# A change to a kernel

A Trainium2 kernel in raw Bass. Each change is traced through the code before it is run; then its result is given, and at the end why.

## The inputs

From the reference program:

~~~python
kernel_name = 'mk_gnn_ffn_d2_gnn_r32_28da9c'
~~~

The reference program's inputs, by name, type and shape:

~~~text
x: float32 [256, 512]
src: int32 [4352]
dst: int32 [4352]
edge_attr_128: float32 [4352, 128]
L0_gnn_W: float32 [512, 512]
L0_gnn_b: float32 [512]
L0_gnn_diffusion_weights: float32 [4]
L0_ffn_gw1: float32 [512, 256]
L0_ffn_gb1: float32 [256]
L0_ffn_gw2: float32 [256, 8]
L0_ffn_gb2: float32 [8]
L0_ffn_we1: float32 [8, 512, 1024]
L0_ffn_be1: float32 [8, 1024]
L0_ffn_we2: float32 [8, 1024, 512]
L0_ffn_be2: float32 [8, 512]
L1_gnn_W1: float32 [512, 640]
L1_gnn_b1: float32 [512]
L1_gnn_W2: float32 [512, 512]
L1_gnn_b2: float32 [512]
L1_gnn_W_ih: float32 [1536, 512]
L1_gnn_W_hh: float32 [1536, 512]
L1_gnn_b_ih: float32 [1536]
L1_gnn_b_hh: float32 [1536]
L1_gnn_gamma: float32 [512]
L1_gnn_beta: float32 [512]
L1_gnn_run_mean: float32 [512]
L1_gnn_run_var: float32 [512]
L1_ffn_router_w: float32 [512, 8]
L1_ffn_router_b: float32 [8]
L1_ffn_Wi: float32 [8, 512, 2048]
L1_ffn_Wh: float32 [8, 512, 2048]
L1_ffn_b: float32 [8, 2048]
L1_ffn_Wo: float32 [8, 512, 512]
L1_ffn_bo: float32 [8, 512]
~~~

## The kernel

This version passes the check below. Parts that the changes do not touch are left out, as marked.

~~~python
import numpy as np
import concourse.bass as bass
from concourse import mybir
from contextlib import ExitStack
P = 128
T = 256
NT = T // P
D = 512
KB = D // P
E = 8
LOW = 32
MORE = 2 * T // (P + 1)
EDGES = 4352
ET = EDGES // P
C = 512
EPS = 1e-5
RAW = 4
SPL = 4
# ... lines 19 to 32 left out
def moe_order(layer, n_in, n_out):
    order = []
    for step in range(E + 1):
        if step < E:
            order += [(layer, "in", step, c) for c in range(n_in)]
# ... lines 38 to 43 left out
GNN_ORDER = [("gnn", "W1")] + [("gnn", "Whh", g) for g in range(3)] + [("gnn", "W2")] \
    + [("gnn", "Wih", g) for g in range(3)]
ORDER = [("L0", "W")] + FFN_ORDER + GNN_ORDER + LSTM_ORDER
CHUNK = {key: n for n, key in enumerate(ORDER)}
def moe_store(layer, n_in):
    return [(layer, "in", e, c) if c < n_in else (layer, "out", e, c - n_in)
            for e in range(E) for c in range(EC)]
STORE = [("L0", "W")] + moe_store("ffn", FFN_IN) + GNN_ORDER + moe_store("lstm", LSTM_IN)
PLACE = {key: n for n, key in enumerate(STORE)}
def build(nc, A, out, node_rows):
# ... lines 54 to 59 left out
    with ctx:
# ... lines 61 to 65 left out
        whi = [sb(f"whi{i}", [P, KB, C], f32r) for i in range(SPL)]
        wlo = [sb(f"wlo{i}", [P, KB, C], f32r) for i in range(SPL)]
        x = sb("x", [P, NT, D])
        xn = sb("xn", [P, NT, D])
# ... lines 70 to 165 left out
        with ExitStack() as st:
            g1_xT_hi = sb("g1_xT_hi", [P, NT, KB, P], f32r, st)
            g1_xT_lo = sb("g1_xT_lo", [P, NT, KB, P], f32r, st)
            A_sb = sb("A_sb", [P, NT, D], f32, st)
            gh = sb("gh", [P, NT, 3, D], f32, st)
# ... lines 171 to 174 left out
            gsel = sb("gsel", [P, 3, P], f32r, st)
# ... lines 176 to 189 left out
            with ExitStack() as st2:
# ... lines 191 to 195 left out
                rz = sb("rz", [P, NT, 3, D], f32, st2)
            edge_space = sb("edge_space", [P, 40 * 256], f32, st)
            w1e = sb("w1e", [P, D], f32, st)
            g2s = sb("g2s", [P, D], f32, st)
            g2b = sb("g2b", [P, D], f32, st)
# ... lines 201 to 206 left out
        B = [ctx.enter_context(nc.psum_tensor(f"bank{i}", [P, C], f32)) for i in range(8)]
# ... lines 208 to 255 left out
        def both_tiles(eng, n, first_tile, value, chunk):
            if n == 0:
                eng.wait_ge(first_tile, value)
            else:
                eng.wait_ge(chunk_used, chunk + 1)
        class Run:
            def __init__(self, name, layer):
                self.layer = layer
                self.n_in, self.n_out = (FFN_IN, FFN_OUT) if layer == 0 else (LSTM_IN, LSTM_OUT)
# ... lines 265 to 281 left out
                self.base = CHUNK[self.order[0]]
# ... lines 283 to 286 left out
            def chunk(self, kind, e, c):
                if e >= E:
                    return self.end + EC * (e - E) + (c if kind == "in" else self.n_in + c)
                return self.base + self.at[(self.tag, kind, e, c)]
            def used(self, q):
                return (chunk_used, q + 1) if q < self.end else (self.more_used, q - self.end + 1)
            def lo(self, q):
                return (lo_cut, q + 1) if q < self.end else (self.more_lo, q - self.end + 1)
            def gathers(self, e):
                return 2 * (e // 2 + 1) if e < E else e + 1
            def last_in(self, e):
                return self.chunk("in", e, self.n_in - 1)
            def last_out(self, e):
                return self.chunk("out", e, self.n_out - 1)
        ffn, lstm = Run("ffn", 0), Run("lstm", 1)
        gate = {n: sem(f"gate_{n}") for n in (
            "hid_ps", "hid_sb", "lg_ps", "shift", "exp", "d", "dexp", "mask", "pos_ps", "route", "turner", "zero",
            "combT", "more", "xn_cut", "par", "rows")}
        g0 = {n: sem(f"g0_{n}") for n in ("hot", "used", "cnt", "turn_ps", "adj", "h_ps", "xT_hi",
                                          "h", "h_hi", "h_lo", "wh", "u_ps", "ra", "ra_hi", "ra_lo",
                                          "sq_ps", "sq_hi", "sq_lo", "v", "v_hi", "v_lo", "ps")}
        more_chain = [sem("ffn_more_chain"), sem("lstm_more_chain")]
        g1 = {n: sem(f"g1_{n}") for n in (
# ... lines 310 to 316 stand in the diff
        block = ctx.enter_context(nc.Block())
        weights = A["weights"]
        @block.sync
        def _(sp):
            sp.dma_start(x[:, :, :], A["x"].rearrange("(n p) d -> p n d", p=P)).then_inc(x_in, 16)
            def load(n, former_cut, arrived, source):
                if former_cut:
                    sp.wait_ge(*former_cut)
                sp.dma_start(raw[n % RAW][:, :, :], source).then_inc(arrived, 16)
            def main(keys):
                for key in keys:
                    n = CHUNK[key]
                    load(n, (lo_cut, n - RAW + 1) if n >= RAW else None, raw_in[n % RAW],
                         weights[PLACE[key], :, :, :])
            def more(run):
                sp.wait_ge(gate["more"], run.layer + 1)
                table = more_i[run.layer]
                number = sp.value_load(table[0:1, 0:1], min_val=0, max_val=MORE)
                for job in range(MORE):
                    with sp.If(number > job):
                        expert = sp.value_load(table[0:1, 1 + job:2 + job], min_val=0, max_val=E - 1)
                        for c in range(EC):
                            q = EC * job + c
                            first = PLACE[(run.tag, "in", 0, 0)] + c
                            load(run.end + q, run.lo(run.end + q - RAW), run.more_in[q % RAW],
                                 weights[bass.ds(expert * EC + first, 1), :, :, :]
# ... lines 343 to 367 left out
        def _(pool):
# ... lines 369 to 380 left out
            bn_link = Chain(pool, pool_chain)
# ... lines 382 to 389 left out
            def low_rows(nth):
                n = (2 if nth == 1 else 3) * C
                pool.wait_ge(gate["xn_cut"], 2 * nth)
                pool.tensor_tensor(b_rows[LOW:LOW + E, 0:n], b_raw[LOW:LOW + E, 0:n],
                                   b_rows[LOW:LOW + E, 0:n].bitcast(f32), ALU.subtract).then_inc(gate["rows"], 1)
# ... lines 395 to 403 left out
            for dst, name in ((g2v, "run_var"), (b1, "b1"), (g2s, "gamma"),
                              (g2b, "beta"), (g2m, "run_mean")):
# ... lines 406 to 414 left out
            pool.wait_ge(gate["rows"], 1)
            bn_link(pool.tensor_scalar(g2v[:, :], g2v[:, :], EPS, None, ALU.add))
            bn_link(pool.tensor_tensor(g2v[:, :], g2v[:, :], minus_half[:, 0:1].to_broadcast([P, D]), ALU.pow))
            bn_link(pool.tensor_tensor(g2s[:, :], g2s[:, :], g2v[:, :], ALU.mult))
            bn_link(pool.tensor_tensor(g2m[:, :], g2m[:, :], g2s[:, :], ALU.mult))
            bn_link(pool.tensor_tensor(g2b[:, :], g2b[:, :], g2m[:, :], ALU.subtract))
            root(2)
            for r in range(4):
                pool.dma_start(gb_raw[r:r + 1, :], A["L1_gnn_b_ih" if r % 2 == 0 else "L1_gnn_b_hh"]).then_inc(par3, 16)
            pool.memset(gb_rows[:, :].bitcast(f32), 0.0).then_inc(gate["zero"], 1)
            pool.iota(g1_it[:, :, :], [[0, 3], [0, P]], base=0, channel_multiplier=1,
                      allow_small_or_imprecise_dtypes=True).then_inc(gate["par"], 1)
            pool.wait_ge(xn_ok, 3 * NT)
            pool.indirect_dma_start(
                out=mp[:, SUMS - 1, :], out_offset=None, in_=A["x"],
                in_offset=bass.IndirectOffsetOnAxis(ap=src_i[:, 0:1], axis=0)).then_inc(g1["warm"], 16)
            for n in range(NT):
                pool.wait_ge(g1["a_sb"], n + 1)
                pool.dma_start(node_rows[n * P:(n + 1) * P, :], A_sb[:, n, :]).then_inc(g1["a_out"], 16)
            pool.wait_ge(g1["rows"], 2)
            pool.wait_ge(g1["a_out"], 16 * NT)
            for t in range(ET):
                if t >= GATH:
                    pool.wait_ge(g1["mp"], t - GATH + 1)
# ... lines 439 to 447 stand in the diff
        @block.scalar
        def _(act):
            act.dma_start(src_i[:, :], A["src"]).then_inc(src_in, 16)
            act.dma_start(dst_i[:, :], A["dst"]).then_inc(dst_in, 16)
            def cut_hi(n):
                act.wait_ge(raw_in[n % RAW], 16 * (n // RAW + 1))
                if n >= SPL:
                    act.wait_ge(chunk_used, n - SPL + 1)
                act.activation(whi[n % SPL][:, :, :], raw[n % RAW][:, :, :], ACT.Copy).then_inc(hi_cut, 1)
            def more_hi(run, q):
                act.wait_ge(run.more_in[(q - run.end) % RAW], 16 * ((q - run.end) // RAW + 1))
                act.wait_ge(*run.used(q - SPL))
                act.activation(whi[q % SPL][:, :, :], raw[q % RAW][:, :, :], ACT.Copy)\
                   .then_inc(run.more_hi, 1)
            done = [0]
            def cut_to(n):
                while done[0] < n:
                    cut_hi(done[0])
                    done[0] += 1
# ... lines 467 to 470 left out
            def experts(run):
                def cuts(upto):
                    cut_to(min(upto, run.base + len(run.order)))
# ... lines 474 to 482 left out
                def outputs(e):
                    act.wait_ge(*run.used(run.last_out(e)))
                    act.wait_ge(run.gt_sb, e + 1)
                    act.activation(y_hi[:, :], B[7][:, :], ACT.Copy,
                                   scale=wslot[:, e % 3:e % 3 + 1]).then_inc(run.y_cut, 1)
# ... lines 488 to 492 left out
                def results(e):
# ... lines 494 to 498 left out
                    for c, f in ((0, ACT.Sigmoid), (1, ACT.Tanh), (2, ACT.Sigmoid)):
# ... lines 500 to 505 left out
                def more_cuts(first, upto):
                    for q in range(max(first, run.end), upto):
# ... lines 508 to 544 left out
            cut_to(1)
# ... lines 546 to 548 left out
            cut_to(2)
# ... lines 550 to 555 left out
            for n in range(NT):
                act.activation(g0_wh[:, 0, n, :], g0_h[:, n, :], ACT.Copy, scale=g0_w[:, 2:3]).then_inc(g0["wh"], 1)
# ... lines 558 to 565 left out
            for n in range(NT):
                act.activation(g0_wh[:, 1, n, :], g0_h[:, n, :], ACT.Copy, scale=g0_w[:, 0:1]).then_inc(g0["wh"], 1)
            cut_to(4)
            def gating(nth):
                act.wait_ge(xn_ok, NT * (2 * nth - 1) + NT)
                xT_copy(2 * nth - 1, xnT)
                cut_to(SPL if nth == 1 else CHUNK[LSTM_ORDER[0]] + SPL)
                act.activation(xn_hi[:, :, :], xn[:, :, :], ACT.Copy).then_inc(gate["xn_cut"], 1)
# ... lines 574 to 576 left out
                if nth == 1:
# ... lines 578 to 583 left out
                    cut_to(SPL + 1)
# ... lines 585 to 588 left out
            first = CHUNK[("gnn", "W1")]
            cut_to(first + 2)
            for n in range(NT):
                act.wait_ge(xt_ps, 2 * NT + n + 1)
                act.activation(g1_xT_hi[:, n, :, :], quarters(B[5 - n]), ACT.Copy).then_inc(xt_sb, 1)
            act.wait_ge(par2, 16 * 7)
            act.activation(w1e_hi[:, :], w1e[:, :], ACT.Copy).then_inc(g1["w1e_hi"], 1)
            cut_to(first + 3)
            act.wait_ge(par3, 16 * 4)
            act.wait_ge(gate["zero"], 2)
            act.activation(gb_rows[0:4, :], gb_raw[:, :], ACT.Copy).then_inc(g1["rows"], 1)
            cut_to(first + SPL)
            def ea_cut(g):
                n = min(GRP, ET - g * GRP) * P
                act.wait_ge(ea_in[g % 3], 16 * (g // 3 + 1))
                if g >= 2:
                    act.wait_ge(g1["e_ps"], GRP * (g - 1))
                act.activation(ea_hi[:, g % 2, 0:n], ea[:, g % 3, 0:n], ACT.Copy).then_inc(g1["ea_hi"], 1)
            ea_cut(0)
            ea_cut(1)
# ... lines 609 to 619 stand in the diff
                    act.wait_ge(g1["sum_ps"], t - MSG + 1)
                act.activation(m_hi[:, t % MSG, :], mp[:, t % SUMS, :], ACT.Relu).then_inc(g1["m_hi"], 1)
                if t % GRP == 1 and t // GRP + 1 < NG and t >= GRP:
                    ea_cut(t // GRP + 1)
            act.wait_ge(g1["sum_ps"], ET)
            for b in range(2):
                act.activation(s1_hi[:, 2 * b:2 * b + 2, :], two_blocks(B[b]), ACT.Copy).then_inc(g1["s1_hi"], 1)
            cut_to(first + 2 * SPL - 1)
            gh_copy(2, 0)
            for b in range(2):
                act.wait_ge(g1["agg"], b + 1)
                act.activation(ag_hi[:, 2 * b:2 * b + 2, :], agg[:, 2 * b:2 * b + 2, :],
                               ACT.Copy).then_inc(g1["ag_hi"], 1)
            gh_copy(2, 1)
# ... lines 634 to 642 stand in the diff
            gating(2)
            experts(lstm)
        @block.vector
        def _(dve):
            link = Chain(dve, dve_chain)
            def cut_lo(n):
                dve.wait_ge(hi_cut, n + 1)
                dve.tensor_tensor(wlo[n % SPL][:, :, :], raw[n % RAW][:, :, :],
                                  whi[n % SPL][:, :, :].bitcast(f32), ALU.subtract).then_inc(lo_cut, 1)
            def more_lo(run, q):
                dve.wait_ge(run.more_hi, q - run.end + 1)
                dve.tensor_tensor(wlo[q % SPL][:, :, :], raw[q % RAW][:, :, :],
                                  whi[q % SPL][:, :, :].bitcast(f32), ALU.subtract).then_inc(run.more_lo, 1)
            done = [0]
            def cut_to(n):
                while done[0] < n:
                    cut_lo(done[0])
                    done[0] += 1
            def layernorm(layer, between=None):
# ... lines 662 to 667 left out
                dve.tensor_scalar(var_eps[:, :], mv[:, :, 1], EPS, None, ALU.add).then_inc(var_ok, 1)
# ... lines 669 to 671 left out
                for n in range(NT):
                    dve.tensor_scalar(xn[:, n, :], x[:, n, :], mv[:, n, 0:1], rstd[:, n:n + 1],
                                      ALU.subtract, ALU.mult).then_inc(xn_ok, 1)
# ... lines 675 to 684 left out
            def edge_hots(first, last):
                for t in range(first, last):
# ... lines 687 to 696 left out
            cut_to(1)
            for n in range(NT):
                dve.wait_ge(g0["xT_hi"], n + 1)
                dve.tensor_tensor(g0_xT_lo[:, n, :, :], quarters(B[5 - n]),
                                  g0_xT_hi[:, n, :, :].bitcast(f32), ALU.subtract).then_inc(xt_sb, 1)
            edge_hots(HOTS[2], HOTS[3])
            dve.wait_ge(par0, 32)
            for n in range(NT):
                both_tiles(dve, n, g0["h_ps"], 1, 0)
                dve.tensor_tensor(g0_h[:, n, :], B[2 + n][:, :], g0_b[:, :], ALU.add).then_inc(g0["h"], 1)
            dve.wait_ge(g0["turn_ps"], 1)
            dve.wait_ge(g0["cnt"], NT)
            for n in range(NT):
                ins = dve.tensor_tensor(g0_sum[:, n, :], B[6][:, n * T:(n + 1) * T], g0_cnt[:, n, :], ALU.add)
            link(ins)
            for n in range(NT):
                dve.scalar_tensor_tensor(out=g0_adj[:, n, :], in0=g0_sum[:, n, :], scalar=1.0,
                                         in1=eye2[:, n, :], op0=ALU.min, op1=ALU.add).then_inc(g0["adj"], 1)
            for n in range(NT):
                dve.wait_ge(g0["h_hi"], n + 1)
                dve.tensor_tensor(g0_h_lo[:, n, :], g0_h[:, n, :], g0_h_hi[:, n, :].bitcast(f32),
                                  ALU.subtract).then_inc(g0["h_lo"], 1)
            dve.wait_ge(g0["adj"], NT)
            link(dve.tensor_reduce(g0_rs[:, :], g0_adj[:, :, :].bitcast(f32), AX, ALU.add))
            link(dve.tensor_scalar(g0_rs[:, :], g0_rs[:, :], 1.0, None, ALU.max))
            link(dve.reciprocal(g0_rinv[:, :], g0_rs[:, :]))
            for n in range(NT):
                dve.tensor_scalar(g0_ra[:, n, :], g0_adj[:, n, :].bitcast(f32), g0_rinv[:, n:n + 1], None,
                                  ALU.mult).then_inc(g0["ra"], 1)
            for i, w in ((0, 3), (1, 1)):
                ins = dve.tensor_scalar(g0_rw[:, i, :], g0_rinv[:, :], g0_w[:, w:w + 1], None, ALU.mult)
            link(ins)
            for n in range(NT):
                dve.wait_ge(g0["ra_hi"], n + 1)
                dve.tensor_tensor(g0_ra_lo[:, n, :], g0_ra[:, n, :], g0_ra_hi[:, n, :].bitcast(f32),
                                  ALU.subtract).then_inc(g0["ra_lo"], 1)
            for n in range(NT):
                dve.wait_ge(g0["u_ps"], n + 1)
                dve.wait_ge(g0["wh"], n + 1)
                dve.scalar_tensor_tensor(out=g0_v[:, n, :], in0=B[2 + n][:, :], scalar=g0_rw[:, 0, n:n + 1],
                                         in1=g0_wh[:, 0, n, :], op0=ALU.mult, op1=ALU.add).then_inc(g0["v"], 1)
            for n in range(NT):
                dve.wait_ge(g0["v_hi"], n + 1)
                dve.tensor_tensor(g0_v_lo[:, n, :], g0_v[:, n, :], g0_v_hi[:, n, :].bitcast(f32),
                                  ALU.subtract).then_inc(g0["v_lo"], 1)
            dve.wait_ge(g0["sq_hi"], 1)
            dve.tensor_tensor(g0_sq_lo[:, :, :], squared(), g0_sq_hi[:, :, :].bitcast(f32),
                              ALU.subtract).then_inc(g0["sq_lo"], 1)
            for n in range(NT):
                dve.wait_ge(g0["wh"], NT + n + 1)
                ins = dve.scalar_tensor_tensor(out=g0_wh[:, 1, n, :], in0=B[2 + n][:, :],
                                               scalar=g0_rw[:, 1, n:n + 1], in1=g0_wh[:, 1, n, :],
                                               op0=ALU.mult, op1=ALU.add)
            link(ins)
            for n in range(NT):
                dve.wait_ge(g0["ps"], n + 1)
                link(dve.scalar_tensor_tensor(out=g0_h[:, n, :], in0=B[4 + n][:, :], scalar=g0_rinv[:, n:n + 1],
                                              in1=g0_wh[:, 1, n, :], op0=ALU.mult, op1=ALU.add))
                link(dve.scalar_tensor_tensor(out=x[:, n, :], in0=g0_h[:, n, :], scalar=0.0,
                                              in1=x[:, n, :], op0=ALU.max, op1=ALU.add))
            dve.tensor_reduce(deg[:, :], B[6][:, :].rearrange("p (n t) -> p n t", n=NT), AX, ALU.add)
# ... lines 758 to 763 left out
            def gating(nth):
# ... lines 765 to 771 left out
                dve.tensor_scalar(turner[:, :, P:TURN], iota_t[:, 0:2 * WJ].unsqueeze(1).to_broadcast([P, NT, 2 * WJ]),
                                  0.0, None, ALU.mult)
                cut_to(SPL if nth == 1 else CHUNK[LSTM_ORDER[0]] + 3)
                def low_tokens():
                    dve.wait_ge(gate["xn_cut"], 2 * nth - 1)
                    dve.tensor_tensor(xn_lo[:, :, :], xn[:, :, :], xn_hi[:, :, :].bitcast(f32), ALU.subtract)
# ... lines 778 to 781 left out
                ps = B[6][:, 0:NT * E].rearrange("p (n e) -> p n e", n=NT)
                link(dve.tensor_tensor(lg[:, :, :], ps, gb[:, nth - 1:nth, :].to_broadcast([P, NT, E]), ALU.add))
# ... lines 784 to 793 left out
                dve.tensor_tensor(mask[:, :, :], oh[:, :, 0, :], oh[:, :, 1, :], ALU.add)\
                   .then_inc(gate["mask"], 1)
                if nth == 1:
                    dve.tensor_tensor(low[:, :, 0:E], lg[:, :, :], top[:, :, 0:1].to_broadcast([P, NT, E]),
                                      ALU.subtract)
                    dve.tensor_tensor(low[:, :, E], top[:, :, 1], top[:, :, 0], ALU.subtract)\
                       .then_inc(gate["shift"], 1)
                else:
                    dve.tensor_tensor(tw[:, :, 0], top[:, :, 1], top[:, :, 0], ALU.subtract).then_inc(gate["d"], 1)
                dve.wait_ge(gate["mask"], nth)
                link(dve.tensor_scalar(penal[:, :, :], mask[:, :, :], -1000.0, 1000.0, ALU.mult, ALU.add))
# ... lines 805 to 807 left out
                ps = B[6][:, 32:32 + NT * E].rearrange("p (n e) -> p n e", n=NT)
                link(dve.tensor_tensor(posm[:, :, :], ps, penal[:, :, :], ALU.add))
                dve.tensor_scalar(over[:, :], B[6][:, 64:64 + E], float(P), None, ALU.is_gt).then_inc(gate["route"], 1)
            def expert_weights(nth):
                if nth == 1:
                    dve.wait_ge(gate["exp"], 1)
                    link(dve.tensor_reduce(red2[:, :], pr[:, :, 0:E], AX, ALU.add))
                    link(dve.reciprocal(red[:, :], red2[:, :]))
                    link(dve.tensor_scalar(tw[:, :, 1], pr[:, :, E], 1.0, None, ALU.subtract))
                    dve.tensor_tensor(tw[:, :, 0], tw[:, :, 1], red[:, :], ALU.mult).then_inc(gate["d"], 1)
                dve.wait_ge(gate["dexp"], nth)
                link(dve.tensor_scalar(tw[:, :, 2], tw[:, :, 1], 1.0, None, ALU.add))
                link(dve.reciprocal(tw[:, :, 2], tw[:, :, 2]))
                link(dve.tensor_tensor(tw[:, :, 3], tw[:, :, 1], tw[:, :, 2], ALU.mult))
                link(dve.tensor_tensor(oh[:, :, :, :], oh[:, :, :, :],
                                       tw[:, :, 2:4].unsqueeze(3).to_broadcast([P, NT, 2, E]), ALU.mult))
                link(dve.tensor_tensor(comb[:, :, :], oh[:, :, 0, :], oh[:, :, 1, :], ALU.add))
                link(dve.tensor_copy(turner[:, :, P:P + E], comb[:, :, :]))
                dve.tensor_tensor(turner[:, :, P + WJ:P + WJ + E], comb[:, :, :],
                                  turner[:, :, P:P + E].bitcast(f32), ALU.subtract).then_inc(gate["turner"], 1)
            def more_experts(nth):
                dve.wait_ge(gate["route"], nth)
                link(dve.tensor_tensor_scan(rank[:, :], tri[:, P:P + E], over[:, :], 0.0, ALU.mult, ALU.add))
                for job in range(MORE):
                    link(dve.scalar_tensor_tensor(out=picked[:, job, :], in0=rank[:, :], scalar=job + 1.0,
                                                  in1=over[:, :], op0=ALU.is_equal, op1=ALU.mult))
                    link(dve.tensor_tensor(prod[:, 0, :], picked[:, job, :], iota_t[:, 0:E], ALU.mult))
                    link(dve.tensor_reduce(ids[:, 1 + job:2 + job], prod[:, 0, :], AX, ALU.add))
# ... lines 836 to 838 left out
            def experts(run):
                more_link = Chain(dve, more_chain[run.layer])
                def cuts(upto):
                    cut_to(min(upto, run.base + len(run.order)))
# ... lines 843 to 851 left out
                def xe_two(e):
                    for half in range(2):
                        dve.wait_ge(run.xe_hi, e + half + 1)
                        ks = slice(half * KB // 2, (half + 1) * KB // 2)
                        dve.tensor_tensor(xe_lo[:, ks, :, :], halves(B[4 if half else 6]),
                                          xe_hi[:, ks, :, :].bitcast(f32), ALU.subtract).then_inc(run.xe_lo, 1)
                def xe_one(e):
                    dve.wait_ge(run.xe_hi, e + 1)
                    dve.tensor_tensor(xe_lo[:, :, e % 2, :], quarters(B[6]), xe_hi[:, :, e % 2, :].bitcast(f32),
                                      ALU.subtract).then_inc(run.xe_lo, 1)
                    turned_g(e)
                def turned_g(e):
# ... lines 864 to 866 left out
                    dve.tensor_reduce(wslot[:, e % 3:e % 3 + 1], turned[:, :, P + e:TURN:WJ],
                                      mybir.AxisListType.XY, ALU.add).then_inc(run.gt_sb, 1)
                def outputs(e):
                    dve.wait_ge(run.y_cut, 2 * e + 1)
                    dve.wait_ge(run.gt_sb, e + 1)
                    dve.scalar_tensor_tensor(out=y_lo[:, :], in0=B[7][:, :], scalar=wslot[:, e % 3:e % 3 + 1],
                                             in1=y_hi[:, :].bitcast(f32), op0=ALU.mult,
                                             op1=ALU.subtract).then_inc(run.y_cut, 1)
                def turned(e):
                    for b in range(run.banks_h):
                        dve.wait_ge(run.hT_hi, run.banks_h * e + b + 1)
                        dve.tensor_tensor(hT_lo[:, KB * b:KB * b + KB, :], quarters(B[5 - b]),
                                          hT_hi[:, KB * b:KB * b + KB, :].bitcast(f32),
                                          ALU.subtract).then_inc(run.hT_lo, 1)
                def results(e):
                    if run.layer == 1:
# ... lines 883 to 885 left out
                        dve.tensor_tensor(act3[:, 0, :], act3[:, 0, :], act3[:, 1, :], ALU.mult)\
# ... lines 887 to 890 left out
                        dve.tensor_tensor(act3[:, 2, :], act3[:, 2, :], act3[:, 1, :], ALU.mult)\
                           .then_inc(run.h_ok, 1)
                def more_cuts(first, upto):
                    for q in range(max(first, run.end), upto):
                        more_lo(run, q)
                def prepare(e):
                    job = e - E
                    for n in range(NT):
                        for i, table in enumerate((posm, comb)):
                            ins = dve.tensor_tensor(prod[:, NT * i + n, :], table[:, n, :],
                                                    picked[:, job, :], ALU.mult)
                    more_link(ins)
                    more_link(dve.tensor_reduce(more_pc[:, job, :], prod[:, :, :], AX, ALU.add))
                    weight = more_pc[:, job, NT:2 * NT]
                    more_link(dve.tensor_copy(turner[:, :, P + e], weight))
                    dve.tensor_tensor(turner[:, :, P + WJ + e], weight, turner[:, :, P + e].bitcast(f32),
                                      ALU.subtract)
                    expert = ids[:, 1 + job:2 + job]
                    dve.tensor_scalar(sel_m[:, 0:1], sel_v[:, 0:1], expert, None, ALU.is_equal)
                    more_link(dve.tensor_scalar(sel_m[:, 1:2], sel_v[:, 0:1], float(LOW), expert,
                                                ALU.subtract, ALU.is_equal))
# ... lines 912 to 968 left out
                for n in range(NT):
                    ins = dve.tensor_tensor(x[:, n, :], x[:, n, :], B[n][:, :], ALU.add)
# ... lines 971 to 978 left out
            for n in range(NT):
                ins = dve.tensor_scalar(A_sb[:, n, 0:T], eye2[:, n, :], deg[:, n:n + 1], None, ALU.mult)
            ins.then_inc(g1["deg_d"], 1)
            first = CHUNK[("gnn", "W1")]
            cut_to(first + 1)
            dve.wait_ge(xt_sb, 3 * NT)
            for n in range(NT):
                dve.tensor_tensor(g1_xT_lo[:, n, :, :], quarters(B[5 - n]),
                                  g1_xT_hi[:, n, :, :].bitcast(f32), ALU.subtract).then_inc(xt_sb, 1)
            cut_to(first + 2)
            dve.wait_ge(gate["par"], 2)
            link(dve.tensor_scalar(galpha[:, :], node_id[0:4, 0:1], 2.0, -1.0, ALU.is_ge, ALU.mult))
            for i, row in ((2, 0.0), (1, 1.0)):
                link(dve.tensor_scalar(g1_t[:, i, :], g1_it[:, i, :], row, None, ALU.is_equal))
                link(dve.scalar_tensor_tensor(out=gsel[:, i, :], in0=g1_it[:, i, :], scalar=row + 2.0,
                                              in1=g1_t[:, i, :], op0=ALU.is_equal, op1=ALU.max))
            dve.tensor_scalar(gsel[:, 0, :], g1_it[:, 0, :], 0.0, None, ALU.is_ge).then_inc(g1["gsel"], 1)
            dve.wait_ge(par2, 16 * 7)
            for n in range(NT):
                both_tiles(dve, n, g1["a_ps"], 1, CHUNK[("gnn", "W1")])
                dve.tensor_tensor(A_sb[:, n, :], B[2 + n][:, :], b1[:, :], ALU.add).then_inc(g1["a_sb"], 1)
            dve.wait_ge(g1["rows"], 1)
            dve.scalar_tensor_tensor(out=gb_rows[0:4, :], in0=gb_rows[0:4, :].bitcast(f32),
                                     scalar=galpha[:, 0:1], in1=gb_raw[:, :],
                                     op0=ALU.mult, op1=ALU.add).then_inc(g1["rows"], 1)
            cut_to(first + SPL)
# ... lines 1005 to 1007 left out
            dve.tensor_tensor(w1e_lo[:, :], w1e[:, :], w1e_hi[:, :].bitcast(f32), ALU.subtract)\
               .then_inc(g1["w1e_lo"], 1)
            def ea_cut(g):
                n = min(GRP, ET - g * GRP) * P
                dve.wait_ge(g1["ea_hi"], g + 1)
                dve.tensor_tensor(ea_lo[:, g % 2, 0:n], ea[:, g % 3, 0:n],
                                  ea_hi[:, g % 2, 0:n].bitcast(f32), ALU.subtract).then_inc(g1["ea_lo"], 1)
            ea_cut(0)
            ea_cut(1)
            cut_to(first + SPL + 1)
            def m_cut(t):
                dve.wait_ge(g1["m_hi"], t + 1)
                dve.scalar_tensor_tensor(out=m_lo[:, t % MSG, :], in0=mp[:, t % SUMS, :], scalar=0.0,
                                         in1=m_hi[:, t % MSG, :].bitcast(f32), op0=ALU.max,
                                         op1=ALU.subtract).then_inc(g1["m_lo"], 1)
# ... lines 1023 to 1028 left out
            for t in range(ET):
# ... lines 1030 to 1037 left out
                dve.tensor_tensor(mp[:, t % SUMS, :], B[2 + t % EBANKS][:, :], gath[:, t % GATH, :], ALU.add)\
                   .then_inc(g1["mp"], 1)
                if t >= 1:
                    m_cut(t - 1)
                if t % GRP == 2 and t // GRP + 1 < NG and t >= GRP:
                    ea_cut(t // GRP + 1)
            m_cut(ET - 1)
            dve.wait_ge(g1["sum_ps"], ET)
            for b in range(2):
                dve.wait_ge(g1["s1_hi"], b + 1)
                dve.tensor_tensor(s1_lo[:, 2 * b:2 * b + 2, :], two_blocks(B[b]),
                                  s1_hi[:, 2 * b:2 * b + 2, :].bitcast(f32), ALU.subtract).then_inc(g1["s1_lo"], 1)
            cut_to(first + 2 * SPL - 1)
            for b in range(2):
                dve.wait_ge(g1["agg_ps"], b + 1)
                for k in range(2 * b, 2 * b + 2):
                    ins = dve.scalar_tensor_tensor(out=agg[:, k, :], in0=deg_row[:, :], scalar=b2c[:, k:k + 1],
                                                   in1=two_blocks(B[2 + b])[:, k - 2 * b, :],
                                                   op0=ALU.mult, op1=ALU.add)
                ins.then_inc(g1["agg"], 1)
            for b in range(2):
                dve.wait_ge(g1["ag_hi"], b + 1)
                dve.tensor_tensor(ag_lo[:, 2 * b:2 * b + 2, :], agg[:, 2 * b:2 * b + 2, :],
# ... lines 1061 to 1088 stand in the diff
            gating(2)
            experts(lstm)
# ... lines 1091 to 1100 stand in the diff
                    pe.matmul(ps, xh[:, blocks + k, :], wlo[w % SPL][:, k, :], start=False, stop=False)
                if lo_ready:
                    pe.wait_ge(*lo_ready)
                for k in range(KB):
                    ins = pe.matmul(ps, xl[:, blocks + k, :], whi[w % SPL][:, k, :], start=False,
                                    stop=last and k == KB - 1)
                return ins
            def has_chunk(n):
                pe.wait_ge(lo_cut, n + 1)
            def keep_busy(bank, n):
                for _ in range(n):
                    pe.matmul(bank[:, :].rearrange("p (k t) -> p k t", k=2), iota_b[:, 0:P],
                              iota_b[:, :].unsqueeze(1).to_broadcast([P, 2, T]), start=True, stop=True)
            def turn_x(layer):
                for n in range(NT):
                    pe.wait_ge(xn_ok, NT * layer + n + 1)
                    for k in range(KB):
                        ins = pe.transpose(quarters(B[5 - n])[:, k, :], xn[:, n, k * P:(k + 1) * P], ident)
                    ins.then_inc(xt_ps, 1)
            def count_edges(first, last):
                for t in range(first, last):
# ... lines 1122 to 1130 left out
            for n in range(NT):
                pe.wait_ge(g0["xT_hi"], n + 1)
                for k in range(KB):
                    pe.matmul(B[2 + n][:, :], g0_xT_hi[:, n, k, :], whi[0][:, k, :], start=k == 0, stop=False)
            has_chunk(0)
            for n in range(NT):
                pe.wait_ge(xt_sb, n + 1)
                for k in range(KB):
                    pe.matmul(B[2 + n][:, :], g0_xT_hi[:, n, k, :], wlo[0][:, k, :], start=False, stop=False)
                    ins = pe.matmul(B[2 + n][:, :], g0_xT_lo[:, n, k, :], whi[0][:, k, :], start=False,
# ... lines 1141 to 1143 left out
            keep_busy(B[7], 2)
# ... lines 1145 to 1150 left out
            keep_busy(B[7], 5)
# ... lines 1152 to 1160 left out
            keep_busy(B[0], 6)
# ... lines 1162 to 1169 left out
            keep_busy(B[0], 6)
# ... lines 1171 to 1173 left out
            for n in range(NT):
                for m in range(NT):
                    hi, lo = (part[:, m, n * P:(n + 1) * P] for part in (g0_sq_hi, g0_sq_lo))
                    ins = mm3(B[4 + n][:, :], hi, lo, g0_v_hi[:, m, :], g0_v_lo[:, m, :], m == 0, m == NT - 1)
                ins.then_inc(g0["ps"], 1)
            def gating(nth):
                turn_x(2 * nth - 1)
                keep_busy(B[0], 2)
# ... lines 1182 to 1198 left out
                keep_busy(B[0], 5)
# ... lines 1200 to 1211 left out
            def biases(nth):
                pe.wait_ge(gate["combT"], 2 * nth)
                for n in range(NT):
                    pe.matmul(B[n][:, :], combT[:, n * P:(n + 1) * P], b_out[:, :], start=True, stop=False,
                              skip_group_check=True)
            def experts(run):
                def columns(e, n):
                    return G[:, (e // 2) % 2, n, e % 2, :]
                def gather_two(e):
# ... lines 1221 to 1227 left out
                    for k in range(KB):
                        ps = halves(B[6 if k < KB // 2 else 4])[:, k % (KB // 2), :, :]
                        for n in range(NT):
                            both = G[:, (e // 2) % 2, n, :, :]
                            pe.matmul(ps, xn_hi[:, n, k * P:(k + 1) * P], both, start=n == 0, stop=False)
                            ins = pe.matmul(ps, xn_lo[:, n, k * P:(k + 1) * P], both,
# ... lines 1234 to 1258 left out
                def first_product(e):
                    pe.wait_ge(run.xe_hi, run.gathers(e))
                    for c in range(run.n_in):
# ... lines 1262 to 1265 left out
                        rows = (sel[:, e:e + 1] if e < E else sel_more[:, e - E:e - E + 1]).to_broadcast([P, P])
                        product(B[2 + c][:, :], xe_hi[:, :, e % 2, :], xe_lo[:, :, e % 2, :], q, 0,
                                (run.xe_lo, run.gathers(e)), True, False)
                        if e == 0 and c == 0:
                            pe.wait_ge(gate["rows"], run.layer + 1)
                        ins = pe.matmul(B[2 + c][:, :], rows, b_rows[:, c * C:(c + 1) * C],
                                        start=False, stop=True)
                        ins.then_inc(run.used(q)[0], 1)
                def weighted_sum(e):
                    pe.wait_ge(run.y_cut, 2 * e + 2)
                    pe.wait_ge(run.gt_sb, e + 1)
                    for n in range(NT):
                        lhs = GT[:, e % 3, n * P:(n + 1) * P]
                        pe.matmul(B[n][:, :], lhs, y_hi[:, :], start=False, stop=False,
                                  skip_group_check=True)
                        ins = pe.matmul(B[n][:, :], lhs, y_lo[:, :], start=False,
                                        stop=e >= E - 1, skip_group_check=True)
# ... lines 1283 to 1301 left out
                keep_busy(B[0], 2)
# ... lines 1303 to 1327 left out
                keep_busy(B[2], 5 if run.layer else 2)
# ... lines 1329 to 1344 left out
            keep_busy(B[0], 27)
# ... lines 1346 to 1348 left out
            keep_busy(B[2], 20)
            pe.wait_ge(layer_done, 2)
            turn_x(2)
            pe.wait_ge(g1["ones"], 1)
            pe.wait_ge(g1["deg_d"], 1)
            for n in range(NT):
                ins = pe.matmul(B[0][:, 0:T], ones[:, :], A_sb[:, n, 0:T], start=n == 0, stop=n == NT - 1)
            ins.then_inc(g1["deg_ps"], 1)
            q = CHUNK[("gnn", "W1")]
            has_chunk(q)
            for n in range(NT):
                pe.wait_ge(xt_sb, 2 * NT + n + 1)
                ins = product(B[2 + n][:, :], g1_xT_hi[:, n, :, :], g1_xT_lo[:, n, :, :], q, 0,
                              (xt_sb, 3 * NT + n + 1), True, True)
                ins.then_inc(g1["a_ps"] if n == 0 else chunk_used, 1)
            pe.wait_ge(g1["gsel"], 1)
            def whh(g, n):
                q = CHUNK[("gnn", "Whh", g)]
                has_chunk(q)
                ps = B[(6, 2, 4)[g] + n]
                if g == 1:
# ... lines 1370 to 1379 stand in the diff
                    ins.then_inc(chunk_used, 2 if g == 2 else 1)
            for g in range(2):
                for n in range(NT):
                    whh(g, n)
            pe.wait_ge(g1["w1e_lo"], 1)
            def edge_product(t):
                g, j = t // GRP, t % GRP
                if j == 0:
                    pe.wait_ge(g1["ea_lo"], g + 1)
# ... lines 1389 to 1395 stand in the diff
            def edge_sum(t):
                pe.wait_ge(g1["m_lo"], t + 1)
                pe.wait_ge(g1["hot"], t + 1)
                for k in range(KB):
                    ps = two_blocks(B[k // 2])[:, k % 2, :]
                    pe.matmul(ps, m_hi[:, t % MSG, k * P:(k + 1) * P], onehot[:, t % HOT1, :],
                              start=t == 0 and k % 2 == 0, stop=False, skip_group_check=True)
                    ins = pe.matmul(ps, m_lo[:, t % MSG, k * P:(k + 1) * P], onehot[:, t % HOT1, :],
                                    start=False, stop=t == ET - 1, skip_group_check=True)
                ins.then_inc(g1["sum_ps"], 1)
            for t in range(ET + EAHEAD):
                if t < ET:
                    edge_product(t)
                if t >= EAHEAD:
                    edge_sum(t - EAHEAD)
            pe.wait_ge(g1["mp"], ET)
            whh(2, 0)
            pe.wait_ge(g1["s1_hi"], 2)
            q = CHUNK[("gnn", "W2")]
            has_chunk(q)
            for b in range(2):
                for m in range(2 * b, 2 * b + 2):
                    ps = two_blocks(B[2 + b])[:, m - 2 * b, :]
                    for k in range(KB):
                        pe.matmul(ps, whi[q % SPL][:, k, m * P:(m + 1) * P], s1_hi[:, k, :], start=k == 0, stop=False)
                        pe.matmul(ps, wlo[q % SPL][:, k, m * P:(m + 1) * P], s1_hi[:, k, :], start=False, stop=False)
                    pe.wait_ge(g1["s1_lo"], 2)
                    for k in range(KB):
                        ins = pe.matmul(ps, whi[q % SPL][:, k, m * P:(m + 1) * P], s1_lo[:, k, :],
                                        start=False, stop=k == KB - 1)
                ins.then_inc(g1["agg_ps"], 1)
# ... lines 1427 to 1445 stand in the diff
def kernel(**inputs):
    import numpy as _np
    import concourse.bacc as _bacc
    from concourse import mybir as _mybir
    from concourse.bass_utils import run_bass_kernel_spmd as _run
    a = {k: _np.asarray(v) for k, v in inputs.items()}
    W1T, W2T, WihT, WhhT = (a["L1_gnn_" + n].T for n in ("W1", "W2", "W_ih", "W_hh"))
    def block(w, r, c):
        return w[r * C:(r + 1) * C, c * C:(c + 1) * C]
    def matrix(key):
        kind = key[0]
        if kind == "L0":
            return a["L0_gnn_W"]
        if kind == "ffn":
            return block(a["L0_ffn_we1"][key[2]], 0, key[3]) if key[1] == "in" else \
                block(a["L0_ffn_we2"][key[2]], key[3], 0)
        if kind == "lstm":
            return block(a["L1_ffn_Wi"][key[2]], 0, (0, 2, 3)[key[3]]) if key[1] == "in" else \
                a["L1_ffn_Wo"][key[2]]
# ... lines 1465 to 1468 left out
        return block(WhhT if key[1] == "Whh" else WihT, 0, key[2])
# ... lines 1470 to 1495 left out
~~~

## The check

Each version is built for the chip and then run in the instruction-level simulator with its race detector on. The run must end, and the outputs must be finite and agree with the reference within bounds. A version can fail by a data race, a semaphore race, a deadlock, NaN or inf, wrong values, a read of memory that it has not written, or a refusal by the build. The simulator fills memory that was never written with NaN and refuses most reads of bytes that still belong to an earlier tile.

## Change 1, to the kernel above

~~~diff
--- before.py
+++ after.py
@@ -310,7 +310,7 @@
             "a_ps", "a_sb", "a_out", "gh_ps", "gh_sb", "w1e_hi", "w1e_lo", "ea_hi", "ea_lo", "e_ps",
             "mp", "m_hi", "m_lo", "hot", "sum_ps", "s1_hi", "s1_lo", "agg_ps", "agg", "ag_hi", "ag_lo",
             "deg_d", "deg_ps", "ones", "warm",
-            "gi_ps", "rz_in", "rz", "n_in", "n", "rows", "gsel", "x_base")}
+            "gi_ps", "z_in", "r", "u", "n_in", "n", "rows", "gsel")}
         ea_in = [sem(f"g1_ea_in{i}") for i in range(3)]
         gath_in = [sem(f"g1_gath_in{i}") for i in range(GATH)]
         out_done = sem("out_done")
@@ -439,9 +439,6 @@
                 pool.indirect_dma_start(
                     out=gath[:, t % GATH, :], out_offset=None, in_=node_rows[:, :],
                     in_offset=bass.IndirectOffsetOnAxis(ap=src_i[:, t:t + 1], axis=0)).then_inc(gath_in[t % GATH], 16)
-            for n in range(NT):
-                bn_link(pool.tensor_tensor(x[:, n, :], x[:, n, :], g2b[:, :], ALU.add))
-                pool.tensor_tensor(x[:, n, :], x[:, n, :], xn[:, n, :], ALU.add).then_inc(g1["x_base"], 1)
             root(3)
             moe_params(A["lstm_b"], A["L1_ffn_bo"])
             low_rows(2)
@@ -609,11 +606,10 @@
             def gh_copy(g, n):
                 both_tiles(act, n, g1["gh_ps"], g + 1, CHUNK[("gnn", "Whh", g)])
                 act.activation(gh[:, n, g, :], B[(6, 2, 4)[g] + n][:, :], ACT.Copy).then_inc(g1["gh_sb"], 1)
-            for g in range(2):
-                for n in range(NT):
-                    gh_copy(g, n)
-                if g == 0:
-                    cut_to(first + SPL + 1)
+            both_tiles(act, 1, None, 0, CHUNK[("gnn", "Whh", 0)])
+            cut_to(first + SPL + 1)
+            for n in range(NT):
+                gh_copy(1, n)
             for t in range(ET):
                 act.wait_ge(g1["mp"], t + 1)
                 if t >= MSG:
@@ -634,9 +630,12 @@
             cut_to(first + 2 * SPL)
             cut_to(first + 2 * SPL + 1)
             for n in range(NT):
-                for g in range(2):
-                    act.wait_ge(g1["rz_in"], 2 * n + g + 1)
-                    act.activation(rz[:, n, g, :], rz[:, n, g, :], ACT.Sigmoid).then_inc(g1["rz"], 1)
+                both_tiles(act, n, g1["gi_ps"], 1, CHUNK[("gnn", "Wih", 0)])
+                act.activation(rz[:, n, 0, :], B[6 + n][:, :], ACT.Sigmoid).then_inc(g1["r"], 1)
+            for n in range(NT):
+                act.wait_ge(g1["z_in"], n + 1)
+                act.activation(rz[:, n, 1, :], rz[:, n, 1, :], ACT.Sigmoid, scale=-1.0).then_inc(g1["u"], 1)
+            for n in range(NT):
                 act.wait_ge(g1["n_in"], n + 1)
                 act.activation(rz[:, n, 2, :], rz[:, n, 2, :], ACT.Tanh).then_inc(g1["n"], 1)
             cut_to(first + 2 * SPL + 3)
@@ -1061,28 +1060,32 @@
                                   ag_hi[:, 2 * b:2 * b + 2, :].bitcast(f32), ALU.subtract).then_inc(g1["ag_lo"], 1)
             cut_to(first + 2 * SPL)
             for n in range(NT):
-                for g in range(2):
-                    both_tiles(dve, n, g1["gi_ps"], g + 1, CHUNK[("gnn", "Wih", g)])
-                    dve.tensor_tensor(rz[:, n, g, :], B[2 * g + n][:, :], gh[:, n, g, :], ALU.add)\
-                       .then_inc(g1["rz_in"], 1)
-                    if n == 0 and g == 0:
-                        cut_to(first + 2 * SPL + 1)
-                dve.wait_ge(g1["rz"], 2 * n + 1)
-                dve.wait_ge(g1["gh_sb"], 2 * NT + n + 1)
-                link(dve.tensor_tensor(rz[:, n, 0, :], rz[:, n, 0, :], gh[:, n, 2, :], ALU.mult))
-                dve.wait_ge(g1["rz"], 2 * n + 2)
-                dve.wait_ge(g1["x_base"], n + 1)
-                link(dve.tensor_tensor(gh[:, n, 0, :], rz[:, n, 1, :], xn[:, n, :], ALU.mult))
-                link(dve.tensor_tensor(gh[:, n, 0, :], gh[:, n, 0, :], g2s[:, :], ALU.mult))
+                link(dve.tensor_tensor(gh[:, n, 0, :], xn[:, n, :], g2s[:, :], ALU.mult))
+                dve.tensor_tensor(A_sb[:, n, :], xn[:, n, :], g2b[:, :], ALU.add)
                 link(dve.tensor_tensor(x[:, n, :], x[:, n, :], gh[:, n, 0, :], ALU.add))
-                link(dve.scalar_tensor_tensor(out=gh[:, n, 1, :], in0=rz[:, n, 1, :], scalar=1.0,
-                                              in1=g2s[:, :], op0=ALU.subtract, op1=ALU.mult))
+                link(dve.tensor_tensor(x[:, n, :], x[:, n, :], A_sb[:, n, :], ALU.add))
+            cut_to(first + 2 * SPL + 1)
+            for n in range(NT):
+                dve.wait_ge(g1["r"], n + 1)
+                dve.wait_ge(g1["gh_sb"], NT + n + 1)
+                ins = dve.tensor_tensor(rz[:, n, 0, :], rz[:, n, 0, :], gh[:, n, 2, :], ALU.mult)
+            link(ins)
+            for n in range(NT):
+                both_tiles(dve, n, g1["gi_ps"], 2, CHUNK[("gnn", "Wih", 1)])
+                dve.tensor_tensor(rz[:, n, 1, :], B[2 + n][:, :], gh[:, n, 1, :], ALU.add)\
+                   .then_inc(g1["z_in"], 1)
+            for n in range(NT):
+                dve.wait_ge(g1["u"], n + 1)
+                link(dve.tensor_tensor(gh[:, n, 0, :], gh[:, n, 0, :], rz[:, n, 1, :], ALU.mult))
+                dve.tensor_tensor(gh[:, n, 1, :], rz[:, n, 1, :], g2s[:, :], ALU.mult)
+                link(dve.tensor_tensor(x[:, n, :], x[:, n, :], gh[:, n, 0, :], ALU.subtract))
+            for n in range(NT):
                 both_tiles(dve, n, g1["gi_ps"], 3, CHUNK[("gnn", "Wih", 2)])
                 dve.tensor_tensor(rz[:, n, 2, :], rz[:, n, 0, :], B[4 + n][:, :], ALU.add)\
                    .then_inc(g1["n_in"], 1)
                 dve.wait_ge(g1["n"], n + 1)
                 link(dve.tensor_tensor(rz[:, n, 2, :], rz[:, n, 2, :], gh[:, n, 1, :], ALU.mult))
-                link(dve.tensor_tensor(x[:, n, :], x[:, n, :], rz[:, n, 2, :], ALU.subtract))
+                link(dve.tensor_tensor(x[:, n, :], x[:, n, :], rz[:, n, 2, :], ALU.add))
                 if n == 0:
                     dve.bn_stats(stats[:, n, :], x[:, n, :])
             dve.drain().then_inc(layer_done, 1)
@@ -1091,10 +1094,10 @@
             dve.drain().then_inc(layer_done, 1)
         @block.tensor
         def _(pe):
-            def mm3(ps, xh, xl, wh, wl, first, last):
-                pe.matmul(ps, xh, wh, start=first, stop=False)
-                pe.matmul(ps, xh, wl, start=False, stop=False)
-                return pe.matmul(ps, xl, wh, start=False, stop=last)
+            def mm3(ps, xh, xl, wh, wl, first, last, skip=False):
+                pe.matmul(ps, xh, wh, start=first, stop=False, skip_group_check=skip)
+                pe.matmul(ps, xh, wl, start=False, stop=False, skip_group_check=skip)
+                return pe.matmul(ps, xl, wh, start=False, stop=last, skip_group_check=skip)
             def product(ps, xh, xl, w, blocks, lo_ready, first, last):
                 for k in range(KB):
                     pe.matmul(ps, xh[:, blocks + k, :], whi[w % SPL][:, k, :], start=first and k == 0, stop=False)
@@ -1370,10 +1373,10 @@
                     pe.wait_ge(g1["a_sb"], n + 1)
                 for k in range(KB):
                     mm3(ps[:, :], g1_xT_hi[:, n, k, :], g1_xT_lo[:, n, k, :],
-                        whi[q % SPL][:, k, :], wlo[q % SPL][:, k, :], k == 0, False)
+                        whi[q % SPL][:, k, :], wlo[q % SPL][:, k, :], k == 0, False, skip=g == 0)
                 pe.wait_ge(g1["rows"], 2)
                 ins = pe.matmul(ps[:, :], gsel[:, 0 if g < 2 else 1, :], gb_rows[:, g * D:(g + 1) * D],
-                                start=False, stop=True)
+                                start=False, stop=g > 0, skip_group_check=g == 0)
                 if n == 0:
                     ins.then_inc(g1["gh_ps"], 1)
                 else:
@@ -1389,7 +1392,7 @@
                 if t >= EBANKS:
                     pe.wait_ge(g1["mp"], t - EBANKS + 1)
                 elif t == 0:
-                    pe.wait_ge(g1["gh_sb"], 2 * NT)
+                    pe.wait_ge(g1["gh_sb"], NT)
                 mm3(B[2 + t % EBANKS][:, :], ea_hi[:, g % 2, j * P:(j + 1) * P],
                     ea_lo[:, g % 2, j * P:(j + 1) * P], w1e_hi[:, :], w1e_lo[:, :], True, True)\
                     .then_inc(g1["e_ps"], 1)
@@ -1427,19 +1430,20 @@
             whh(2, 1)
             pe.wait_ge(g1["ag_hi"], 2)
             pe.wait_ge(g1["ag_lo"], 2)
-            for n in range(NT):
-                for g in range(3):
-                    q = CHUNK[("gnn", "Wih", g)]
-                    has_chunk(q)
-                    ps = B[2 * g + n]
+            for g in range(3):
+                q = CHUNK[("gnn", "Wih", g)]
+                has_chunk(q)
+                for n in range(NT):
+                    ps = B[(6, 2, 4)[g] + n]
                     if g == 2:
-                        pe.wait_ge(g1["gh_sb"], 2 * NT + n + 1)
+                        pe.wait_ge(g1["gh_sb"], NT + n + 1)
                         pe.matmul(ps[:, :], gsel[:, 2, :], gb_rows[:, g * D:(g + 1) * D], start=True, stop=False)
                     for k in range(KB):
                         ins = mm3(ps[:, :], ag_hi[:, k, n * P:(n + 1) * P], ag_lo[:, k, n * P:(n + 1) * P],
-                                  whi[q % SPL][:, k, :], wlo[q % SPL][:, k, :], g < 2 and k == 0, k == KB - 1)
+                                  whi[q % SPL][:, k, :], wlo[q % SPL][:, k, :], g == 1 and k == 0, k == KB - 1,
+                                  skip=g == 0)
                     ins.then_inc(g1["gi_ps"] if n == 0 else chunk_used, 1)
-            keep_busy(B[6], 30)
+            keep_busy(B[0], 16)
             pe.wait_ge(layer_done, 3)
             gating(2)
             experts(lstm)
~~~

### Trace

1. Hunks in order.
- Semaphore list: `rz_in`, `rz` and `x_base` go; `z_in`, `r` and `u` come.
- Pool: the two adds into `x` that incremented `x_base` are removed.
- ACT: the g=0 `gh_copy` calls are replaced by a bare wait, and only g=1 is copied (banks 2, 3).
- ACT gates: a sigmoid reads `B[6 + n]` directly into `rz[:, n, 0]`; z becomes a sigmoid with `scale=-1.0`.
- DVE: the base of `x` is built here with `gh[:, n, 0]` and `A_sb` as temporaries; the gate algebra is reordered.
- PE `mm3`: new `skip` parameter. `whh`: g=0 leaves its group open.
- PE `edge_product`: the wait drops to `gh_sb` >= NT.
- PE Wih: g is now outermost, the banks are (6, 2, 4)[g] + n, g=0 has no start, and `keep_busy` moves to B[0].

2. Counts of `gh_sb` (NT = 2). The g=1 copies give 1 and 2; `gh_copy(2, 0)` gives 3; `gh_copy(2, 1)` gives 4. The edge wait at t=0 is 2, so B[2] and B[3] have been copied out. PE for g=2 waits 3 then 4, so B[4], B[5] have been copied before `start=True`. DVE waits 3 then 4 before reading `gh[:, n, 2]`, which also covers the g=1 copies read later as `gh[:, n, 1]`. The counts agree.

3. Counts of `gh_ps`. `whh(0,0)`, `whh(1,0)`, `whh(2,0)` still give 1, 2, 3. `gh_copy(1, 0)` waits 2 and `gh_copy(2, 0)` waits 3. The bare `both_tiles(act, 1, None, 0, ...)` takes the else branch, so None is never used.

4. `chunk_used`, with f = CHUNK of W1: W1 gives f+1, Whh0 f+2, Whh1 f+3, `whh(2,1)` adds 2 for f+5. Wih g=0 n=1 gives f+6, g=1 f+7, g=2 f+8. ACT waits f+6 for n=1 of r; DVE waits f+7 for z and f+8 for n. Each n=0 waits `gi_ps` 1, 2, 3, given by g = 0, 1, 2. These match the new g-outer order.

5. Can the chunk cuts deadlock? `cut_hi(f+8)` needs `chunk_used` f+5, met after `whh(2,1)`, and raw slot f+8 needs `lo_cut` f+5, met during the edges. DVE cuts f+7 before its first new loop, so `has_chunk` for all three Wih chunks needs nothing from the gates. DVE `cut_to(f+9)` needs `hi_cut` f+9, which ACT issues before any gate. No cycle is here.

6. Gate handshakes. ACT does r(0), r(1), z(0), z(1), n(0), n(1). DVE waits r 1, 2; gives `z_in` 1, 2; waits u 1, 2; then gives `n_in` 1, waits n 1, gives `n_in` 2, waits n 2. PE needs none of these to finish Wih. It runs to the end.

7. Does anything overwrite the open partial sums in B[6], B[7]? They are written by `whh(0, n)` with `start=k == 0`, and Wih g=0 adds with start False. In between PE runs `whh(1, n)` in banks 2, 3, the edge sums in `B[k // 2]` = 0, 1, `whh(2, n)` in banks 4, 5 and W2 in banks 2, 3. No `keep_busy` lies between. The edge products go to `B[2 + t % EBANKS]`. With EBANKS at most 4 these are banks 2 to 5; with 5 or 6 the `start=True` products would destroy r's partial sum and give wrong values. The line defining EBANKS is left out, so this stays open. The PSUM page says a start clears bits only in its own 2 KiB bank, so starts in banks 0 to 5 leave 6 and 7 alone.

8. Group flags. The g=0 bias matmul has stop False; the last Wih `mm3` at k=3 has stop True with skip. Every g=0 matmul on this bank passes skip. For g=1 `first` is true at k=0; for g=2 the bias matmul starts. r is therefore gh + gi + both biases, as `gsel[:, 0]` (all rows) supplied before.

9. PSUM collisions: ACT reads B[6] after `gi_ps` 1 while PE writes B[7], then banks 2 to 5. DVE reads B[2 + n] and B[4 + n] after their own increments. PE rewrites B[2] for Wih g=1 after `ag_hi` 2, which follows DVE's `agg` reads of that bank. `keep_busy(B[0], 16)` comes after PE has waited `s1_hi` 2 and `s1_lo` 2, the last readers of B[0]. No pair meets.

10. With `x_base` gone, what orders Pool's writes of `g2s` and `g2b` before DVE's reads? Pool's last writes are `bn_link(...)`. A link must wait at once, since unlinked dependents follow links elsewhere, such as the second turner write after `link(dve.tensor_copy(turner...))`. Pool then issues `iota(g1_it...)` with `gate["par"]`, and DVE has `dve.wait_ge(gate["par"], 2)` long before the new loop. The other `par` increment is in left-out lines, but DVE needs this wait to cover `g1_it` itself, which it reads next. That orders g2s and g2b too.

11. `A_sb` as a temporary: its DMA readers to `node_rows` are awaited by Pool at `a_out` 16*NT before the first gather. DVE adds gathered rows from `gath`, whose arrival is awaited in left-out lines feeding those adds, so the overwrite follows the DMA. PE's read for deg was over before `a_sb`.

12. `rz` shares space with `edge_space`, and ACT is now its first writer. It waits `gi_ps` 1; PE reached that after `m_lo` for every t and after `ag_lo` 2, so the reads of `mp`, `m_hi` and `m_lo` by DVE and PE are over. ACT's own Relu reads of `mp` gave `m_hi`, which DVE awaited. Ordered.

13. DVE read-after-write. `A_sb` is written unlinked, then the linked `x` add follows, and only after its wait is `A_sb` read. The Trainium skill's queue-depth section calls the VectorE queue strict FIFO, so the later completion covers the earlier write. `gh[:, n, 1]` is likewise followed by the linked subtract. The two `rz[:, n, 0]` multiplies are covered by `link(ins)`. The z add reads `gh[:, n, 1]` and its overwrite comes after `u`, which depends on it.

14. Algebra. With u = sigmoid(-z_in) = 1 - z, x becomes x + xn*g2s + xn + g2b - xn*g2s*u + n*u*g2s. That is x + xn + g2b + g2s*(z*xn + (1-z)*n), the same as before. The operands are fp32 SBUF with at most one from PSUM.

15. Removed Pool adds carried no wait besides their chain, so `root(3)` and what follows merely come sooner; `low_rows(2)` keeps its `xn_cut` wait. The bodies of `root` and `moe_params` are left out.

16. Weighing: every printed ordering and count closes. The riskiest new access is the accumulation left open in B[6] and B[7] through 34 edge tiles; it holds if EBANKS is at most 4, which no printed line settles. The next is the read of `g2s`/`g2b`, closed by `dve.wait_ge(gate["par"], 2)`. The forecast is a pass, with wrong values as the alternative.

Verdict before the run: it passes the check (chance of passing: 83 in 100).

### Result

The version passed the check. It also gave the right result on a Trainium2 chip.

## Why change 1 passed

A near version failed with a data race:

~~~text
PsumBankConflict: PSUM bank conflict (core 0): PE WRITE(bank6) and the earlier Activation READ(bank6) both use PSUM bank 6, partitions 0-31, and nothing orders them: the earlier instruction is Activation instruction #181 and engine PE is only synchronized with Activation instructions through #179.
Prior Instruction I-1328 : ACT Activation wait:S[g1_gi_ps]>=1 out=[dt.float32@rz_set:[[3072, 128], [1, 512]]] in=[dt.float32@bank6_set:[[512, 128], [1, 512]], 0, 1, 0] func=ActivationFunctionType.Sigmoid  update:S[g1_r]++1
[cut]
~~~

From that version to this one:

~~~diff
--- before.py
+++ after.py
@@ -1444,5 +1444,5 @@
                                   skip=g == 0)
                     ins.then_inc(g1["gi_ps"] if n == 0 else chunk_used, 1)
-            keep_busy(B[6], 30)
+            keep_busy(B[0], 16)
             pe.wait_ge(layer_done, 3)
             gating(2)
~~~

The place most easily broken is PSUM bank 6. In the kernel before the change ACT last read it in `gh_copy(0, 0)`, and PE's `pe.wait_ge(g1["gh_sb"], 2 * NT)` stood between that read and `keep_busy(B[6], 30)`.

The change moves r there. ACT now runs the Sigmoid on `B[6 + n][:, :]`, for n = 0 after `g1_gi_ps` reaches 1, and answers with `g1["r"]`, which only DVE awaits. PE finishes Wih without any wait on it, so a PE write to bank 6 between the Wih products and `pe.wait_ge(layer_done, 3)` is unordered with that read.

The near version kept `keep_busy(B[6], 30)`, and the message names this pair: PE WRITE(bank6) against Activation instruction #181, I-1328, while PE is synchronized only through #179. PSUM's rule in the Trainium skill is the deciding one: two engines must not access the same bank and quadrant at once.

`keep_busy(B[0], 16)` removes the pair. The last readers of B[0] are the s1 cuts, and PE has already passed `pe.wait_ge(g1["s1_hi"], 2)` and `pe.wait_ge(g1["s1_lo"], 2)`. Later PE use of bank 6 in `gating(2)` follows `layer_done` 3, which DVE gives after its waits on `r`.

The trace in hindsight. The forecast was right. Step 9 decided it, by naming `s1_hi` 2 and `s1_lo` 2 as the waits behind the last readers of B[0]; step 6 had set down that PE needs none of the gate handshakes. 

Steps 7 and 16 left EBANKS open; the correct values support at most 4, since five or more edge banks would have restarted the open sum in bank 6. Step 10 rested on the left-out Chain and on an unprinted `par` increment, and step 12 on left-out space lines. The pass reports no race there in the simulator. The right chip result does not by itself prove those orderings.

To carry over. When a product's output moves to another PSUM bank, check every later warm-up or filler matmul on that bank. The writing engine must have waited for the new reader, not merely have signalled it.
